# A change to a kernel

A Trainium2 kernel in Tile for eight cores. Each change is traced through the code before it is run; then its result is given, and at the end why.

## The inputs

From the reference program:

~~~python
kernel_name = 'mk_seq_postln_d1_jaxref_r4_43dfb8'
~~~

The reference program's inputs, by name, type and shape, before any split over the cores:

~~~text
L0_attn_x: bfloat16 [8, 1024, 256]
L0_attn_Wq: bfloat16 [256, 1024]
L0_attn_bq: bfloat16 [1024]
L0_attn_Wk: bfloat16 [256, 1024]
L0_attn_bk: bfloat16 [1024]
L0_attn_Wv: bfloat16 [256, 1024]
L0_attn_bv: bfloat16 [1024]
L0_attn_Wo: bfloat16 [1024, 256]
L0_attn_bo: bfloat16 [256]
L0_ffn_in_proj_w: bfloat16 [768, 256]
L0_ffn_in_proj_b: bfloat16 [768]
L0_ffn_out_proj_w: bfloat16 [256, 256]
L0_ffn_out_proj_b: bfloat16 [256]
L0_ffn_ln1_g: bfloat16 [256]
L0_ffn_ln1_b: bfloat16 [256]
L0_ffn_ln2_g: bfloat16 [256]
L0_ffn_ln2_b: bfloat16 [256]
L0_ffn_wg: bfloat16 [256, 8]
L0_ffn_w1: bfloat16 [8, 256, 1024]
L0_ffn_b1: bfloat16 [8, 1024]
L0_ffn_w2: bfloat16 [8, 1024, 256]
L0_ffn_b2: bfloat16 [8, 256]
~~~

## The kernel

This version passes the check below. Parts that the changes do not touch are left out, as marked.

~~~python
import ml_dtypes
import numpy as np
import concourse.bass as bass
from concourse import mybir
from concourse.kernels.custom_comms.operand import DstId, remote_transfer
from concourse.libnrt import PhysicalAddress, get_dma_mask_from_physical, logical_to_physical_core_id
BF = mybir.dt.bfloat16
F32 = mybir.dt.float32
I16 = mybir.dt.int16
ALU = mybir.AluOpType
AF = mybir.ActivationFunctionType
AX = mybir.AxisListType
NT = 8
GROUPS = [list(range(8))]
MESH = ("core_a", "core_b", "hbm")
MASK_LAG, RED_LAG = 3, 6
UNITS = [[(0, 0)], [(1, 0), (7, 56)], [(2, 0), (6, 48)], [(3, 0), (5, 40)], [(4, 0)]]
def input_shard_spec():
    return {
        "L0_attn_x": (None, MESH, None),
        "L0_ffn_w1": (MESH, None, None),
        "L0_ffn_b1": (MESH, None),
        "L0_ffn_w2": (MESH, None, None),
        "L0_ffn_b2": (MESH, None),
    }
def to_root(arm):
    first = arm.logical - arm.logical % 8
    phys = [logical_to_physical_core_id(first + r, arm.node_id_4, trn_type="TRN2") for r in range(8)]
    return arm.logical % 8, phys[0], [get_dma_mask_from_physical(p, phys[0]) for p in phys]
def _constants():
    p = np.arange(128)
# ... lines 32 to 45 left out
    c["iota8"] = np.tile(np.arange(8.0), (128, 1))
# ... lines 47 to 49 left out
    small["cmask"] = np.tile((np.arange(8)[None, :] < np.arange(8)[:, None]).reshape(1, 64), (8, 1))
    f = lambda d: {k: np.ascontiguousarray(np.asarray(v, dtype=np.float32)) for k, v in d.items()}
    return f(c), f(small)
def kernel(tc, ins, outs):
    nc = tc.nc
    out = outs[0]
    x_in = ins["L0_attn_x"]
    big, small = _constants()
    from contextlib import ExitStack
    es = ExitStack()
    with es:
        cst = es.enter_context(tc.sbuf_pool(name="cst", bufs=1))
        wk = es.enter_context(tc.sbuf_pool(name="wk", bufs=1))
        wpool = es.enter_context(tc.sbuf_pool(name="wpool", bufs=13))
        xpool = es.enter_context(tc.sbuf_pool(name="xpool", bufs=6))
        opool = es.enter_context(tc.sbuf_pool(name="opool", bufs=2))
        wk2 = es.enter_context(tc.sbuf_pool(name="wk2", bufs=2))
        ps_s = es.enter_context(tc.psum_pool(name="ps_s", bufs=2))
        ps_r = es.enter_context(tc.psum_pool(name="ps_r", bufs=1))
        ps_m = es.enter_context(tc.psum_pool(name="ps_m", bufs=2))
        def bass_split(v, o):
            return bass.AP(tensor=v.tensor, offset=v.offset, ap=[list(v.ap[0]), list(v.ap[1]), [o, 2], [1, 8]])
        live = [0]
        def acquire():
            while live[0] >= 2:
                yield 1
            live[0] += 1
        def release():
            live[0] -= 1
        def misc(shape, dtype, name):
            return ps_m.tile(shape, dtype, name=name, tag="misc")
# ... lines 81 to 84 left out
        W = cat.shape[1]
        ctab = nc.inline_tensor(np.ascontiguousarray(cat.astype(bf)), name="ctab")
        cbf = cst.tile([128, W], BF, name="cbf")
# ... lines 88 to 94 left out
        seg = cst.tile([128, 2, 512], BF, name="seg")
# ... lines 96 to 99 left out
        cf = cst.tile([128, 145], F32, name="cf")
        identf, iota8, nhalf, vonef = cf[:, 0:128], cf[:, 128:136], cf[:, 136:137], cf[:, 137:145]
        stab = nc.inline_tensor(np.concatenate([small["ltl"], small["ltd"], small["cmask"]], axis=1), name="stab")
        sm = cst.tile([8, 320], F32, name="sm")
        x1_all = cst.tile([128, NT, 256], BF, name="x1_all")
        y1_all = cst.tile([128, NT, 256], BF, name="y1_all")
        moe_all = cst.tile([128, NT, 256], BF, name="moe_all")
        scr = [t[:].rearrange("p j d -> p (j d)") for t in (x1_all, y1_all, moe_all)]
        XT = {}
        def load_x(j):
            XT[j] = xpool.tile([128, 256], BF, name="xt")
            for z in range(2):
                nc.sync.dma_start(XT[j][z * 64:(z + 1) * 64], x_in[z * 4:(z + 1) * 4].rearrange("l (n j) d -> j l n d", j=NT)[j])
        wq_p = cst.tile([128, 2, 1024], BF, name="wq_p")
        wk_p = cst.tile([128, 2, 1024], BF, name="wk_p")
        wv_p = cst.tile([128, 2, 1024], BF, name="wv_p")
        bqk = cst.tile([128, 2, 1024], BF, name="bqk")
# ... lines 117 to 123 left out
        bvr = wk.tile([8, 16, 8], BF, name="bvr")
        nc.sync.dma_start(bvr[:], ins["L0_attn_bv"][:].rearrange("(h b k) -> b h k", b=8, k=8))
        nc.sync.dma_start(cf[:], ftab[:, :])
        KBb = cst.tile([128, 2, 8, 2, 4, 8, 16], BF, name="KBb")
        KB = [KBb[:, i] for i in range(2)]
        QB = [cst.tile([128, 8, 2, 4, 64], BF, name=f"QB{i}") for i in range(2)]
        VB = [cst.tile([128, 8, 4, 2, 64], BF, name=f"VB{i}") for i in range(2)]
        kslot = wk.tile([128, 8, 16], BF, name="kslot")
        def init_blocks(i, eng):
            eng.memset(QB[i][:], 0.0)
            eng.memset(VB[i][:], 0.0)
            if i == 0:
                eng.tensor_copy(kslot[:], cs["kneg"].rearrange("p (h u) -> p h u", u=1).to_broadcast([128, 8, 16]))
            eng.tensor_copy(KB[i].rearrange("p g c a h e -> p (g c a) (h e)"),
                            kslot[:].rearrange("p (o h) e -> p o (h e)", o=1).to_broadcast([128, 64, 128]))
            eng.tensor_copy(VB[i][:].rearrange("p b g c m -> p (b g c) m")[:, :, 0:8],
                            cs["vone"].rearrange("p (o h) -> p o h", o=1).to_broadcast([128, 64, 8]))
# ... lines 141 to 146 left out
        bv_t = cst.tile([128, 8], BF, name="bv_t")
# ... lines 148 to 150 left out
        def late_inputs():
# ... lines 152 to 158 left out
            bqk2b = wk.tile([128, 4], BF, name="bqk2b")
# ... lines 160 to 165 left out
            wg_b = wk.tile([128, 2, 8], BF, name="wg_b")
# ... lines 167 to 172 left out
        wo_t = cst.tile([128, 8, 256], BF, name="wo_t")
        bias_rows = cst.tile([128, 3, 256], BF, name="bias_rows")
        bqk2 = cst.tile([128, 4], F32, name="bqk2")
        gb = cst.tile([128, 4, 256], BF, name="gb")
        wg_f = cst.tile([128, 2, 8], F32, name="wg_f")
        qz = [cst.tile([128, 4, 128], BF, name=f"qz{i}") for i in range(2)]
        vxs = [cst.tile([128, 4, 65], BF, name=f"vx{i}") for i in range(2)]
        oh_all = cst.tile([128, NT, 8], BF, name="oh_all")
        ohsum = cst.tile([128, NT + 1, 8], BF, name="ohsum")
        Ks = [nc.dram_tensor(f"Ks{j}", [8, 128, 128], BF) for j in range(NT)]
        Qs = [nc.dram_tensor(f"Qs{j}", [16, 128, 128], BF) for j in range(NT)]
        OHD = [nc.dram_tensor(f"OHD{j}", [8, 128], BF) for j in range(NT)]
        ND = [nc.dram_tensor(f"ND{j}", [16, 128, 128], BF) for j in range(NT)]
        w12_all = cst.tile([128, 8, 512], BF, name="w12_all")
        bb8 = cst.tile([8, 256], BF, name="bb8")
        def expert_weights():
            w1s = scr[0].rearrange("p (a f) -> p a f", a=2)
            nc.gpsimd.dma_start(w1s, ins["L0_ffn_w1"][0].rearrange("(a p) f -> p a f", p=128))
            w2s = scr[1].rearrange("p (a f) -> p a f", a=8)
            nc.gpsimd.dma_start(w2s, ins["L0_ffn_w2"][0].rearrange("(a p) f -> p a f", p=128))
            b1s = wk.tile([128, 8], BF, name="b1s")
            with nc.allow_non_contiguous_dma(reason="bias permutes"):
                nc.sync.dma_start(b1s[:], ins["L0_ffn_b1"][0].rearrange("(a p) -> p a", p=128))
            b2s = wk.tile([1, 256], BF, name="b2s")
            nc.sync.dma_start(b2s[:], ins["L0_ffn_b2"][:, :])
            w1T = scr[2].rearrange("p (a f) -> p a f", a=8)
            for q in range(4):
                pt = misc([128, 2, 2, 128], BF, "pt")
                for f in range(2):
                    for a in range(2):
                        nc.tensor.transpose(pt[:, f, a], w1s[:, a, (q * 2 + f) * 128:(q * 2 + f + 1) * 128], ident)
                nc.vector.tensor_copy(w1T[:, q * 2:q * 2 + 2], pt[:].rearrange("p f a d -> p f (a d)"))
            mine = wk.tile([128, 512], BF, name="mine")
            pw = misc([128, 2, 256], F32, "pw")
            for a in range(2):
                for f in range(8):
                    nc.tensor.matmul(pw[:, a], lhsT=w1T[:, f, a * 128:(a + 1) * 128], rhs=w2s[:, f], start=f == 0, stop=f == 7)
            nc.vector.tensor_copy(mine[:], pw[:].rearrange("p a d -> p (a d)"))
            pb = misc([1, 256], F32, "pb")
            for f in range(8):
                nc.tensor.matmul(pb[:], lhsT=b1s[:, f:f + 1], rhs=w2s[:, f], start=f == 0, stop=f == 7)
            bbm = wk.tile([1, 256], BF, name="bbm")
            nc.vector.tensor_tensor(out=bbm[:], in0=pb[:], in1=b2s[:], op=ALU.add)
            bb_all = wk.tile([1, 8, 256], BF, name="bb_all", tag="s4k")
            with tc.collective(replica_groups=GROUPS, shared_outs=[w12_all[:], bb_all[:]], sems=2) as cc:
                s0, s1 = cc.sems
                cc.remote_dma_broadcast_einops(w12_all[:], mine[:], remote_sem=s0, repeat="R p f -> S p R f")
                cc.remote_dma_broadcast_einops(bb_all[:], bbm[:], remote_sem=s1, repeat="R p f -> S p R f")
                cc.wait_inc(s0, 16, acquire=[w12_all[:]])
                cc.wait_inc(s1, 16, acquire=[bb_all[:]])
            bbd = nc.dram_tensor("bbd", [8, 256], BF)
            nc.sync.dma_start(bbd[:, :].rearrange("(o e) f -> o e f", o=1), bb_all[:])
            nc.sync.dma_start(bb8[:], bbd[:, :])
        winT = cst.tile([128, 2, 768], BF, name="winT")
        woutT = cst.tile([128, 2, 256], BF, name="woutT")
        def proj_weights():
            wi = wk.tile([128, 6, 256], BF, name="wi", tag="s4k")
            nc.gpsimd.dma_start(wi[:], ins["L0_ffn_in_proj_w"][:, :].rearrange("(a p) f -> p a f", p=128))
            for h in range(3):
                pt = misc([128, 2, 2, 128], BF, "pt")
                for a in range(2):
                    for d in range(2):
                        nc.tensor.transpose(pt[:, d, a], wi[:, h * 2 + a, d * 128:(d + 1) * 128], ident)
                nc.vector.tensor_scalar(out=winT[:, :, h * 256:(h + 1) * 256], in0=pt[:].rearrange("p d a f -> p d (a f)"),
                                        scalar1=0.125 if h == 0 else 1.0, scalar2=None, op0=ALU.mult)
            wo2 = wk.tile([128, 2, 256], BF, name="wo2", tag="t1")
            nc.gpsimd.dma_start(wo2[:], ins["L0_ffn_out_proj_w"][:, :].rearrange("(a p) f -> p a f", p=128))
            pt = misc([128, 2, 2, 128], BF, "pt")
            for a in range(2):
                for d in range(2):
                    nc.tensor.transpose(pt[:, d, a], wo2[:, a, d * 128:(d + 1) * 128], ident)
            nc.vector.tensor_copy(woutT[:], pt[:].rearrange("p d a f -> p d (a f)"))
        def transposed(src, name):
            yield from acquire()
            pt = misc([128, 2, 128], BF, name + "_pt")
            for a in range(2):
                nc.tensor.transpose(pt[:, a], src[:, a * 128:(a + 1) * 128], ident)
            yield 1
            t = (wk2 if name == "xT" else wk).tile([128, 2, 128], BF, name=name + "_T", tag=name + "_T")
            nc.vector.tensor_copy(t[:], pt[:])
            release()
            yield 2
            return t
        VT = {}
        def proj(xT, wt, ch):
            pp = misc([128, 512], F32, "pp")
            for a in range(2):
                nc.tensor.matmul(pp[:], lhsT=xT[:, a], rhs=wt[:, a, ch * 512:(ch + 1) * 512], start=a == 0, stop=a == 1)
            return pp
        def proj_evac(pp, which, dst, c):
            nc.vector.tensor_tensor(
                out=dst[:, 0:1024].rearrange("p (h c q) -> p h c q", h=8, c=2)[:, :, c],
                in0=pp[:].rearrange("p (h q) -> p h q", h=8),
                in1=bqk[:, which, c * 512:(c + 1) * 512].rearrange("p (h q) -> p h q", h=8), op=ALU.add)
        def stage_a(j):
            xT = yield from transposed(XT[j][:], "xT")
            kn = wk.tile([128, 1024], BF, name="kn")
            qm = wk.tile([128, 2048], BF, name="qm")
            kp = wk.tile([128, 1024], BF, name="kp", tag="kp")
            for c in range(2):
                yield from acquire()
                pp = proj(xT, wk_p, c)
                yield 1
                proj_evac(pp, 1, kn, c)
                release()
                yield 1
            (nc.scalar.copy if j == 0 else nc.gpsimd.tensor_copy)(
                kp[:].rearrange("p (s k b) -> p s b k", k=8, b=2), kn[:].rearrange("p (s b k) -> p s b k", k=8, b=2))
            nc.sync.dma_start(Ks[j][:, :, :].rearrange("h t e -> t h e"), kp[:].rearrange("t (h e) -> t h e", h=8))
            pmns = [wk.tile([128, 512], BF, name=f"pmn{i}") for i in range(2)]
            for c in range(2):
                yield from acquire()
                pp = proj(xT, wq_p, c)
                hs = slice(c * 512, (c + 1) * 512)
                nc.vector.tensor_tensor_scan(out=qm[:, 1024 + c * 512:1536 + c * 512], data0=seg[:, 0], data1=kn[:, hs], initial=-1e30, op0=ALU.add, op1=ALU.max)
                yield 1
                proj_evac(pp, 0, qm, c)
                release()
                yield 1
                nc.vector.tensor_tensor_scan(out=pmns[c][:], data0=seg[:, 1], data1=kn[:, hs], initial=1e30, op0=ALU.add, op1=ALU.min)
                yield 1
            for c in range(2):
                hs = slice(c * 512, (c + 1) * 512)
                pmx, pmn = qm[:, 1024 + c * 512:1536 + c * 512], pmns[c]
                nc.vector.tensor_tensor(out=pmx, in0=pmx, in1=qm[:, hs], op=ALU.mult)
                nc.vector.tensor_tensor(out=pmn[:], in0=pmn[:], in1=qm[:, hs], op=ALU.mult)
                nc.vector.tensor_tensor(out=pmx, in0=pmx, in1=pmn[:], op=ALU.max)
                yield 1
            nc.sync.dma_start(Qs[j][:, :, :].rearrange("h t e -> t h e"), qm[:].rearrange("t (h e) -> t h e", h=16))
            vt = wk2.tile([128, 2, 8, 8, 8], BF, name="vt")
            for bh in range(2):
                yield from acquire()
                pv = misc([128, 4, 128], F32, "pv")
                for b4 in range(4):
                    kb = bh * 4 + b4
                    for a in range(2):
                        nc.tensor.matmul(pv[:, b4], lhsT=wv_p[:, a, kb * 128:(kb + 1) * 128], rhs=xT[:, a], start=a == 0, stop=a == 1)
                yield 1
                for hf in range(2):
                    nc.vector.tensor_tensor(
                        out=vt[:, hf, bh * 4:bh * 4 + 4],
                        in0=pv[:].rearrange("p b (l g) -> p b g l", l=8)[:, :, hf * 8:hf * 8 + 8],
                        in1=bv_t[:, bh * 4:bh * 4 + 4].rearrange("p (b o u) -> p b o u", o=1, u=1).to_broadcast([128, 4, 8, 8]), op=ALU.add)
                release()
                VT[j] = vt
                yield 1
        def load_half(j, hf):
            i = (2 * j + hf) % 2
            kbv = KB[i].rearrange("(p x h) g c a e f -> x h p (g c a) e f", p=8, x=2)
            for h in range(8):
                nc.sync.dma_start(kbv[0, h][:, :, h, :],
                                  Ks[j][h].rearrange("(l g) (a e) -> l g a e", l=8, e=16)[:, hf * 8:hf * 8 + 8].rearrange("l g a e -> l (g a) e"))
            qeng = nc.scalar if j == 0 and hf == 0 else nc.sync
            for l in range(8):
                qeng.dma_start(QB[i][l * 16:(l + 1) * 16].rearrange("p g c t q -> p (g c) t q")[:, :, l % 4, :],
                               Qs[j][:, l * 16 + hf * 8:l * 16 + hf * 8 + 8, :].rearrange("h g (c q) -> h (g c) q", c=2))
        def build_v(j, hf, sc):
            vt = VT[j]
            for h in range(8):
                yield
                nc.gpsimd.tensor_scalar(
                    out=VB[sc][:].rearrange("p b g c m -> p b (g c) m")[:, :, :, 8 + h * 4:12 + h * 4],
                    in0=vt[:, hf, :, sc * 4:sc * 4 + 4].rearrange("p b g (c t) -> p b (g c) t", c=2),
                    scalar1=vonef[:, h:h + 1], scalar2=None, op0=ALU.mult)
        def score_buf(i, sc, u, hf):
            g0 = sc * 4
            wd = 64 if u < 4 else 32
            ps = ps_s.tile([128, 2, 512], F32, name="ps")
            for gg in range(2 if u < 4 else 4):
                g = g0 + hf * 2 + gg
                for kb, o in UNITS[u]:
# ... lines 344 to 351 left out
            w = wpool.tile([128, 2, 512], BF, name="w")
            nc.scalar.activation(w[:], ps[:], AF.Exp)
            return w
        def mask_buf(u, w):
            wd = 64 if u < 4 else 32
            v = w[:].rearrange("p r (t q) -> p (r t) q", q=wd)
            o = UNITS[u][-1][1]
            if o == 0:
                v = v[:, :, 0:8]
                m = cs["mmask"].rearrange("p (o q) -> p o q", o=1).to_broadcast([128, 1024 // wd, 8])
            else:
                v = bass_split(v, o)
                m = cs["mmask"].rearrange("p (o u q) -> p o u q", o=1, u=1).to_broadcast([128, 1024 // wd, 2, 8])
            nc.vector.tensor_tensor(out=v, in0=v, in1=m, op=ALU.min)
        def reduce_part(pr, sc, gp, u, wt):
            wd = 64 if u < 4 else 32
            for gg in range(2):
                g4 = gp * 2 + gg
                gi = gg if u < 4 else g4
                for kb, o in UNITS[u]:
                    n = 64 - 8 * kb
                    for c in range(2):
                        for r in range(2):
                            rhs = wt[r * 64:(r + 1) * 64, c, gi * 4 * wd:(gi + 1) * 4 * wd].rearrange("p (t q) -> p t q", t=4)[:, :, o:o + n]
                            nc.tensor.matmul(
                                pr[c * 64:(c + 1) * 64, r, gg * 256:(gg + 1) * 256].rearrange("p (t q) -> p t q", t=4)[:, :, 8 * kb:64],
                                lhsT=VB[sc][r * 64:(r + 1) * 64, kb, g4, c, :],
                                rhs=rhs, start=kb == 0 and gg == 0, stop=kb in (4, 7), skip_group_check=True, tile_position=(r * 64, c * 64))
        def evac(pr, sc, gp, o_t):
            ev = nc.scalar.copy if gp else nc.vector.tensor_copy
            gl = sc * 4 + gp * 2
            ev(o_t[:, :, gl:gl + 2].rearrange("p t g r q -> p r g t q"), pr[:].rearrange("p r (g t q) -> p r g t q", g=2, t=4))
        def reduce_super(sc, wl, o_t):
            pr = ps_r.tile([128, 2, 512], F32, name="pr")
# ... lines 386 to 395 left out
            pr = ps_r.tile([128, 2, 512], F32, name="pr")
# ... lines 397 to 404 left out
        def store_half(j, hf, o_t):
            o_f = o_t[:].rearrange("p t g r q -> p t (g r q)")
            nv = ND[j][:, :, :].rearrange("h (l g) e -> h l (g e)", l=8)[:, :, hf * 1024:(hf + 1) * 1024]
            for c in range(2):
                eng = nc.scalar if c and j == NT - 1 and hf == 1 else nc.sync
                eng.dma_start(nv[8:16, c * 4:c * 4 + 4], o_f[c * 64:c * 64 + 8])
                for t in range(4):
                    eng.dma_start(nv[0:8, c * 4 + t], o_f[c * 64 + 8 + t:c * 64 + 40 + t:4, t])
        def ln_stats(src, name):
            st = wk2.tile([128, 6], F32, name=name + "_st", tag="ln_st")
            nc.vector.bn_stats(st[:], src)
            mv = wk2.tile([128, 2], F32, name=name + "_mv", tag="ln_mv")
            nc.vector.bn_aggr(mv[:], st[:])
            rs = wk2.tile([128, 1], F32, name=name + "_rs", tag="ln_rs")
            nc.gpsimd.tensor_scalar(out=rs[:], in0=mv[:, 1:2], scalar1=1e-5, scalar2=None, op0=ALU.add)
            nc.gpsimd.tensor_tensor(out=rs[:], in0=rs[:], in1=nhalf, op=ALU.pow)
            return mv, rs
        def ln_apply(dst, src, mv, rs):
            nc.vector.tensor_scalar(out=dst, in0=src, scalar1=mv[:, 0:1], scalar2=rs[:], op0=ALU.subtract, op1=ALU.mult)
        def stage_b(j):
            nd = wk.tile([128, 16, 128], BF, name="nd")
            nc.sync.dma_start(nd[:], ND[j][:, :, :].rearrange("h t e -> t h e"))
            yield 8
            den, at = nd[:, 8:16], nd[:, 0:8]
            rc = wk.tile([128, 8, 128], BF, name="rc", tag="s2kb")
            tn = wk.tile([128, 8, 128], BF, name="tn", tag="kp")
            nc.vector.tensor_scalar(out=rc[:].bitcast(I16), in0=den.bitcast(I16), scalar1=-1.0, scalar2=float(0x7EF3), op0=ALU.mult, op1=ALU.add)
            for it in range(2):
                nc.vector.tensor_tensor(out=tn[:], in0=den, in1=rc[:], op=ALU.mult)
                yield 1
                nc.vector.tensor_scalar(out=tn[:], in0=tn[:], scalar1=-1.0, scalar2=2.0, op0=ALU.mult, op1=ALU.add)
                nc.vector.tensor_tensor(out=rc[:], in0=rc[:], in1=tn[:], op=ALU.mult)
                yield 1
            nc.vector.tensor_tensor(out=at, in0=at, in1=rc[:], op=ALU.mult)
            yield 3
            yield from acquire()
            pt = misc([128, 8, 128], BF, "at_pt")
            for h in range(8):
                nc.tensor.transpose(pt[:, h], at[:, h], ident)
            yield 1
            atT = wk.tile([128, 8, 128], BF, name="atT", tag="s2kb")
            nc.vector.tensor_copy(atT[:], pt[:])
            release()
            yield 2
            yield from acquire()
            po = misc([128, 256], F32, "po")
            for h in range(8):
                nc.tensor.matmul(po[:], lhsT=atT[:, h], rhs=wo_t[:, h], start=h == 0, stop=False)
            nc.tensor.matmul(po[:], lhsT=cs["row0"], rhs=bias_rows[:, 0], start=False, stop=True)
            yield 2
            t1 = wk.tile([128, 256], F32, name="t1")
            nc.vector.tensor_tensor(out=t1[:], in0=po[:], in1=XT[j][:], op=ALU.add)
            release()
            mv, rs = ln_stats(t1[:], "ln0")
            yield 4
            x1f = wk.tile([128, 256], F32, name="x1f")
            ln_apply(x1f[:], t1[:], mv, rs)
            nc.vector.tensor_copy(x1_all[:, j], x1f[:])
            yield 2
            x1T = yield from transposed(x1_all[:, j], "x1T")
            yield from acquire()
            pq = misc([128, 4, 128], F32, "pq")
            pqk = [pq[:, 0:2], pq[:, 2:4]]
            for z in range(2):
                for pr_ in range(2):
                    for a in range(2):
                        nc.tensor.matmul(pqk[z][:, pr_], lhsT=winT[:, a, z * 256 + pr_ * 128:z * 256 + (pr_ + 1) * 128], rhs=x1T[:, a], start=a == 0, stop=a == 1)
            yield 1
            qzt = qz[j % 2]
            bq = bqk2[:].rearrange("p (z r o) -> p z r o", z=2, o=1)
            for par in range(2):
                hs = slice(par * 64, par * 64 + 64)
                nc.vector.tensor_tensor(out=qzt[hs].rearrange("p (r e) t -> p r e t", e=2)[:, :, par], in0=pqk[0][hs],
                                        in1=bq[hs, 0].to_broadcast([64, 2, 128]), op=ALU.add)
            kx = wk.tile([128, 2, 128], BF, name="kx")
            nc.vector.tensor_tensor(out=kx[:], in0=pqk[1], in1=bq[:, 1].to_broadcast([128, 2, 128]), op=ALU.add)
            release()
            yield 2
            vx = vxs[j % 2]
            yield from acquire()
            pv = misc([128, 256], F32, "pv2")
            for a in range(2):
                nc.tensor.matmul(pv[:], lhsT=x1T[:, a], rhs=winT[:, a, 512:768], start=a == 0, stop=False)
            nc.tensor.matmul(pv[:], lhsT=cs["row0"], rhs=bias_rows[:, 1], start=False, stop=True)
            yield 1
            nc.vector.tensor_copy(vx[:, :, 0:64], pv[:].rearrange("p (h q) -> p h q", h=4))
            release()
            yield from acquire()
            pS = misc([128, 4, 128], F32, "pS")
            nc.tensor.matmul(pS[:], lhsT=ident, rhs=cs["amask"].rearrange("p (o i) -> p o i", o=1).to_broadcast([128, 4, 128]), start=True, stop=False, skip_group_check=True)
            for h in range(4):
                nc.tensor.matmul(pS[:, h], lhsT=qzt[:, h], rhs=kx[:, h // 2], start=False, stop=True, skip_group_check=True)
            yield 1
            rm = wk2.tile([128, 4], F32, name="rm")
            nc.vector.reduce_max(rm[:], pS[:], axis=AX.X)
            ms = wk.tile([128, 4, 128], F32, name="ms", tag="s2kb")
# ... lines 501 to 503 left out
            pe = wk.tile([128, 4, 128], BF, name="pe")
            nc.scalar.activation(pe[:], ms[:], AF.Exp)
            yield 2
            yield from acquire()
            pt = misc([128, 4, 128], BF, "pe_pt")
            for h in range(4):
                nc.tensor.transpose(pt[:, h], pe[:, h], ident)
            yield 1
            peT = wk.tile([128, 4, 128], BF, name="peT")
            nc.vector.tensor_copy(peT[:], pt[:])
            release()
            yield 3
            yield from acquire()
            pa = misc([128, 4, 65], F32, "pa")
            for h in range(4):
                nc.tensor.matmul(pa[:, h], lhsT=peT[:, h], rhs=vx[:, h], start=True, stop=True)
            yield 1
            ri = wk2.tile([128, 4], F32, name="ri")
            nc.vector.reciprocal(ri[:], pa[:, :, 64])
            ob = wk.tile([128, 256], BF, name="ob")
            nc.vector.tensor_tensor(out=ob[:].rearrange("p (h q) -> p h q", h=4), in0=pa[:, :, 0:64],
                                    in1=ri[:].rearrange("p (h o) -> p h o", o=1).to_broadcast([128, 4, 64]), op=ALU.mult)
            release()
            yield 3
            oT = yield from transposed(ob[:], "oT")
            yield from acquire()
            pj = misc([128, 256], F32, "pj")
            for a in range(2):
                nc.tensor.matmul(pj[:], lhsT=oT[:, a], rhs=woutT[:, a], start=a == 0, stop=False)
            nc.tensor.matmul(pj[:], lhsT=cs["row0"], rhs=bias_rows[:, 2], start=False, stop=True)
            yield 1
            t2 = wk.tile([128, 256], F32, name="t2")
            nc.vector.tensor_tensor(out=t2[:], in0=pj[:], in1=x1f[:], op=ALU.add)
            release()
            mv, rs = ln_stats(t2[:], "ln1")
            yield 4
            y1f = wk.tile([128, 256], F32, name="y1f")
            nc.vector.scalar_tensor_tensor(out=t2[:], in0=t2[:], scalar=mv[:, 0:1], in1=gb[:, 0], op0=ALU.subtract, op1=ALU.mult)
            nc.vector.scalar_tensor_tensor(out=y1f[:], in0=t2[:], scalar=rs[:], in1=gb[:, 1], op0=ALU.mult, op1=ALU.add)
            nc.gpsimd.tensor_copy(y1_all[:, j], y1f[:])
            yield 3
            yield from acquire()
            pt = misc([128, 2, 128], F32, "y1_pt")
            for a in range(2):
                nc.tensor.transpose(pt[:, a], y1f[:, a * 128:(a + 1) * 128], identf)
            yield 1
            y1T = wk.tile([128, 2, 128], F32, name="y1T")
            nc.vector.tensor_copy(y1T[:], pt[:])
            release()
            y1Tb = wk.tile([128, 2, 128], BF, name="y1Tb")
            nc.gpsimd.tensor_copy(y1Tb[:], y1T[:])
            yield 3
            yield from acquire()
            pg = misc([128, 8], F32, "pg")
            for a in range(2):
                nc.tensor.matmul(pg[:], lhsT=y1T[:, a], rhs=wg_f[:, a], start=a == 0, stop=a == 1)
            yield 2
            lg = wk2.tile([128, 8], F32, name="lg")
            nc.vector.tensor_copy(lg[:], pg[:])
            release()
            mx = wk2.tile([128, 8], F32, name="mx")
            ix = wk2.tile([128, 8], mybir.dt.uint32, name="ix")
            nc.vector.max(mx[:], lg[:])
            nc.vector.max_index(out=ix[:], in_max=mx[:], in_values=lg[:])
            ixf = wk2.tile([128, 1], F32, name="ixf")
            nc.vector.tensor_copy(ixf[:], ix[:, 0:1])
            oh = oh_all[:, j]
            nc.vector.tensor_scalar(out=oh, in0=iota8, scalar1=ixf[:], scalar2=None, op0=ALU.is_equal)
            nc.vector.tensor_tensor(out=ohsum[:, j + 1], in0=ohsum[:, j], in1=oh, op=ALU.add)
            ls = wk2.tile([128, 8], F32, name="ls")
            nc.vector.tensor_scalar(out=ls[:], in0=lg[:], scalar1=mx[:, 0:1], scalar2=None, op0=ALU.subtract)
            yield 2
            ex = wk2.tile([128, 8], F32, name="ex")
            gs = wk2.tile([128, 1], F32, name="gs")
            nc.scalar.activation(ex[:], ls[:], AF.Exp, accum_out=gs[:])
            yield from acquire()
            pt = misc([8, 128], BF, "oh_pt")
            nc.tensor.transpose(pt[:], oh, ident)
            if j == NT - 1:
                yield from acquire()
                cap_counts()
            yield 2 if j < NT - 1 else 0
            ohT = wk.tile([8, 128], BF, name="ohT")
            nc.vector.tensor_copy(ohT[:], pt[:])
            release()
            gate = wk2.tile([128, 1], F32, name="gate")
            ym = wk.tile([128, 2, 8, 128], BF, name="ym", tag="s4k")
            if j < NT - 2:
                nc.vector.reciprocal(gate[:], gs[:])
                mb = wk.tile([128, 8, 128], BF, name="mb", tag="s2k")
                nc.sync.dma_start(OHD[j][:, :], ohT[:])
                nc.sync.dma_start(mb[:], OHD[j][:, :].rearrange("(o e) t -> o e t", o=1).to_broadcast([128, 8, 128]))
                yield 10
                for a in range(2):
                    nc.vector.tensor_tensor(out=ym[:, a], in0=mb[:], in1=y1Tb[:, a].rearrange("p (o t) -> p o t", o=1).to_broadcast([128, 8, 128]), op=ALU.mult)
                    yield 1
                yield 3
            else:
                om = wk.tile([8, 8, 128], BF, name="om", tag="s2k")
# ... lines 603 to 607 left out
                for eh in range(2):
                    yield from acquire()
                    pb = misc([128, 4, 128], F32, "pbc")
                    nc.tensor.matmul(pb[:], lhsT=ones8[:], rhs=om[:, eh * 4:eh * 4 + 4], start=True, stop=True)
# ... lines 612 to 614 left out
                    release()
                    if j == NT - 1 and eh == 0:
                        cap_sums()
                yield 1
            if j == NT - 1:
                yield from acquire()
                cap_keep()
            yield from acquire()
            py = misc([128, 256], F32, "py")
            for e in range(8):
                for a in range(2):
                    nc.tensor.matmul(py[:], lhsT=ym[:, a, e], rhs=w12_all[:, e, a * 256:(a + 1) * 256], start=e == 0 and a == 0, stop=False)
                if e == 3:
                    yield 1
            nc.tensor.matmul(py[:], lhsT=ohT[:], rhs=bb8[:], start=False, stop=True)
            yield 2
            if j < NT - 1:
                nc.vector.tensor_scalar(out=moe_all[:, j], in0=py[:], scalar1=gate[:], scalar2=None, op0=ALU.mult)
                release()
                done_b.add(j)
            else:
                fin["py"], fin["gate"] = py, gate
        for _ in stage_a(0):
            pass
        load_half(0, 0)
        for j in range(1, 3):
            load_x(j)
# ... lines 642 to 645 left out
        cmask = wk.tile([8, 8], F32, name="cmask_t")
        nc.vector.tensor_copy(cmask[:], sm[:, bass.ds(256 + pid * 8, 8)])
        ones8 = wk.tile([8, 128], BF, name="ones8")
        nc.gpsimd.memset(ones8[:], 1.0)
        done_b, fin = set(), {}
        sta, stb = [], []
        red, vq, masks = [], [], []
        slot = [0]
        def at_slot(t, gen):
            while slot[0] < t:
                yield
            yield from gen
        def advance(q):
            while q:
                if next(q[0], "end") == "end":
                    q.pop(0)
                    continue
                return
        def flush_masks(keep):
            while len(masks) > keep:
                mask_buf(*masks.pop(0))
        def step(lst, slow=0):
            for it in list(lst):
                while it[1] <= slot[0]:
                    d = next(it[0], "end")
                    if d == "end":
                        lst.remove(it)
                        break
                    it[1] = slot[0] + (1 if slot[0] > 36 * (NT - 1) + 4 else max(d, slow))
        def pump():
            slot[0] += 1
            advance(red)
            advance(vq)
            step(stb)
            step(sta, 2)
        def finish(j, hf, o_t):
            store_half(j, hf, o_t)
            if hf == 1 and j < NT - 1:
                stb.append([stage_b(j), slot[0] + 4])
            yield
        def main_loop():
# ... lines 687 to 691 left out
            for j in range(NT):
                for hf in range(2):
                    i = (2 * j + hf) % 2
                    o_t = opool.tile([128, 4, 8, 2, 64], BF, name="o_t")
                    for sc in range(2):
                        wl = []
                        for n, (u, gp) in enumerate([(0, 0), (1, 0), (2, 0), (3, 0), (4, 0), (0, 1), (1, 1), (2, 1), (3, 1)]):
# ... lines 699 to 701 left out
                            flush_masks(MASK_LAG)
                            if n == 0 and sc == 0 and hf == 0:
                                if 3 <= j + 2 < NT:
                                    load_x(j + 2)
                                if j == 0:
                                    sta.append([stage_a(1), slot[0] + 1])
                                load_half(j, 1)
                            if n == 3 and sc == 0 and hf == 1 and j + 1 < NT:
                                while sta:
                                    sta[0][1] = 0
                                    step(sta)
                                load_half(j + 1, 0)
                                if j + 2 < NT:
                                    sta.append([stage_a(j + 2), slot[0] + 2])
                            if n == 6 and 1 <= k and k + 1 < len(nxt):
                                vq.append(build_v(*nxt[k + 1]))
                            if n == 0:
                                red.append(at_slot(slot[0] + 3 + RED_LAG, reduce_super(sc, wl, o_t)))
                            pump()
                        k += 1
                    red.append(finish(j, hf, o_t))
            flush_masks(0)
            while red:
                advance(red)
        call = wk.tile([8, 8, 8], F32, name="call")
        ta = wk.tile([8, 2, 8], F32, name="ta")
        keep = wk.tile([128, 2, NT], F32, name="keep")
        PIECES = [(0, 2), (2, 4), (4, 6), (6, 8)]
# ... lines 730 to 733 left out
        def cap_counts():
            pc = misc([8, 8], F32, "pc")
            nc.tensor.matmul(pc[:], lhsT=cs["sell"], rhs=ohsum[:, NT], start=True, stop=True)
            cnt = wk.tile([8, 8], F32, name="cnt")
            nc.vector.tensor_copy(cnt[:], pc[:])
            release()
            cc = fin["cc"]
            cc.remote_dma_broadcast_einops(call[:], cnt[:], remote_sem=cc.sems[0], repeat="R p f -> S p R f")
            cc.wait_inc(cc.sems[0], 16, acquire=[call[:]])
        def cap_sums():
            nc.vector.reduce_sum(ta[:, 0], call[:].rearrange("p r e -> p e r"), axis=AX.X)
            cm2 = wk.tile([8, 8, 8], F32, name="cm2")
            nc.vector.tensor_tensor(out=cm2[:], in0=call[:], in1=cmask[:].rearrange("p (r o) -> p r o", o=1).to_broadcast([8, 8, 8]), op=ALU.mult)
            nc.vector.reduce_sum(ta[:, 1], cm2[:].rearrange("p r e -> p e r"), axis=AX.X)
        def cap_keep():
# ... lines 749 to 752 left out
            bse = wk.tile([128, 8], F32, name="bse")
            nc.vector.tensor_copy(bse[:], pbase[:])
            release()
            ob = wk.tile([128, NT, 8], F32, name="ohbase")
            nc.vector.tensor_tensor(out=ob[:], in0=ohsum[:, 0:NT], in1=bse[:].rearrange("p (o e) -> p o e", o=1).to_broadcast([128, NT, 8]), op=ALU.add)
            nc.vector.tensor_tensor(out=ob[:], in0=ob[:], in1=oh_all[:], op=ALU.mult)
            loc = wk.tile([128, NT], F32, name="loc")
            nc.vector.reduce_sum(loc[:], ob[:], axis=AX.X)
            nc.vector.tensor_scalar(out=keep[:, 0], in0=loc[:], scalar1=1024.0, scalar2=None, op0=ALU.is_lt)
            nc.vector.tensor_scalar(out=keep[:, 1], in0=loc[:], scalar1=1024.0, scalar2=None, op0=ALU.is_ge)
        def bc(ap, w):
            return ap.rearrange("p (o d) -> p o d", o=1).to_broadcast([128, w, 256])
        def rstd(mv, w, name):
            rs = wk2.tile([128, 4], F32, name=name, tag="f_rs")
            nb = wk2.tile([128, 4], F32, name=name + "n", tag="f_nb")
            nc.gpsimd.tensor_scalar(out=rs[:, 0:w], in0=mv[:, 0:w, 1], scalar1=1e-5, scalar2=None, op0=ALU.add)
            nc.gpsimd.tensor_tensor(out=rs[:, 0:w], in0=rs[:, 0:w], in1=nhalf.to_broadcast([128, w]), op=ALU.pow)
            nc.gpsimd.tensor_scalar(out=nb[:, 0:w], in0=mv[:, 0:w, 0], scalar1=-1.0, scalar2=None, op0=ALU.mult)
            nc.gpsimd.tensor_tensor(out=nb[:, 0:w], in0=nb[:, 0:w], in1=rs[:, 0:w], op=ALU.mult)
            return rs, nb
        def both_ends(a, b):
            w = b - a
            for j in range(a, b):
                while j not in done_b:
                    yield
            u1, u0, x1, y1 = moe_all[:, a:b], drop[:, a:b], x1_all[:, a:b], y1_all[:, a:b]
            nc.vector.tensor_tensor(out=u1, in0=u1, in1=y1, op=ALU.add)
            nc.vector.tensor_tensor(out=xb[:, a:b], in0=x1, in1=bc(gb[:, 3], w), op=ALU.add)
            yield
            for src, name in (((u1, y1), "f2"), ((u1, u0), "f3")):
                st = wk2.tile([128, 4, 6], F32, name=name + "_st", tag="f_st")
                mv = wk2.tile([128, 4, 2], F32, name=name + "_mv", tag="f_mv")
# ... lines 785 to 802 left out
        def choose(j):
            nc.scalar.activation(drop[:, j], drop[:, j], AF.Copy, scale=keep[:, 1, j:j + 1])
            nc.vector.scalar_tensor_tensor(out=x1_all[:, j], in0=moe_all[:, j], scalar=keep[:, 0, j:j + 1], in1=drop[:, j], op0=ALU.mult, op1=ALU.add)
        def gather(z):
            a, b = PIECES[z]
            cc = fin["cc"]
            src = x1_all[:, a:b].rearrange("p j d -> p (j d)")
            for arm in tc.SwitchCoreId([mybir.EngineType.Pool], n=512):
                rank, root, masks = to_root(arm)
                pa = PhysicalAddress.from_phys(root)
                cc.remote_dma_fused([remote_transfer(dst_ids=[DstId(rid=pa.rid, pnc=pa.pnc)], dma_engine_mask=masks[rank],
                                                     remote_sem=cc.sems[1 + z].sem, src=src, dst=every[:, z, rank])])
                if rank == 0:
                    cc.wait_inc(cc.sems[1 + z], sum(bin(m).count("1") for m in masks), acquire=[every[:, z]])
        def last_tile():
            j = NT - 1
            py, gate = fin["py"], fin["gate"]
            u = wk.tile([128, 256], F32, name="uf", tag="t2")
            v = wk.tile([128, 256], F32, name="vf", tag="t1")
            gk = wk2.tile([128, 1], F32, name="gk")
# ... lines 823 to 864 left out
        def store(z):
            for l in range(8):
                eng = nc.sync if l % 2 else nc.scalar
                eng.dma_start(out[l].rearrange("(r n z f) d -> z n r (f d)", n=16, r=8, z=4)[z], every[l * 16:(l + 1) * 16, z])
# ... lines 869 to 876 left out
~~~

## The check

Each version is built for the chip and then run in the instruction-level simulator with its race detector on. The run must end, and the outputs must be finite and agree with the reference within bounds. A version can fail by a data race, a semaphore race, a deadlock, NaN or inf, wrong values, a read of memory that it has not written, or a refusal by the build. The simulator fills memory that was never written with NaN and refuses most reads of bytes that still belong to an earlier tile. Tile gives a tile its slot at its first write; tiles of one tag take their slots in the order in which the code first writes them, while other ready work may be reordered; a deadlock over slots is found when the kernel is built.

## Change 1, to the kernel above

~~~diff
--- before.py
+++ after.py
@@ -193,7 +193,7 @@
             b1s = wk.tile([128, 8], BF, name="b1s")
             with nc.allow_non_contiguous_dma(reason="bias permutes"):
                 nc.sync.dma_start(b1s[:], ins["L0_ffn_b1"][0].rearrange("(a p) -> p a", p=128))
-            b2s = wk.tile([1, 256], BF, name="b2s")
+            b2s = wk.tile([1, 256], BF, name="b2s", tag="ob")
             nc.sync.dma_start(b2s[:], ins["L0_ffn_b2"][:, :])
             w1T = scr[2].rearrange("p (a f) -> p a f", a=8)
             for q in range(4):
@@ -202,7 +202,7 @@
                     for a in range(2):
                         nc.tensor.transpose(pt[:, f, a], w1s[:, a, (q * 2 + f) * 128:(q * 2 + f + 1) * 128], ident)
                 nc.vector.tensor_copy(w1T[:, q * 2:q * 2 + 2], pt[:].rearrange("p f a d -> p f (a d)"))
-            mine = wk.tile([128, 512], BF, name="mine")
+            mine = wk.tile([128, 512], BF, name="mine", tag="t2")
             pw = misc([128, 2, 256], F32, "pw")
             for a in range(2):
                 for f in range(8):
@@ -211,7 +211,7 @@
             pb = misc([1, 256], F32, "pb")
             for f in range(8):
                 nc.tensor.matmul(pb[:], lhsT=b1s[:, f:f + 1], rhs=w2s[:, f], start=f == 0, stop=f == 7)
-            bbm = wk.tile([1, 256], BF, name="bbm")
+            bbm = wk.tile([1, 256], BF, name="bbm", tag="kx")
             nc.vector.tensor_tensor(out=bbm[:], in0=pb[:], in1=b2s[:], op=ALU.add)
             bb_all = wk.tile([1, 8, 256], BF, name="bb_all", tag="s4k")
             with tc.collective(replica_groups=GROUPS, shared_outs=[w12_all[:], bb_all[:]], sems=2) as cc:
@@ -426,7 +426,7 @@
             nc.sync.dma_start(nd[:], ND[j][:, :, :].rearrange("h t e -> t h e"))
             yield 8
             den, at = nd[:, 8:16], nd[:, 0:8]
-            rc = wk.tile([128, 8, 128], BF, name="rc", tag="s2kb")
+            rc = wk.tile([128, 8, 128], BF, name="rc")
             tn = wk.tile([128, 8, 128], BF, name="tn", tag="kp")
             nc.vector.tensor_scalar(out=rc[:].bitcast(I16), in0=den.bitcast(I16), scalar1=-1.0, scalar2=float(0x7EF3), op0=ALU.mult, op1=ALU.add)
             for it in range(2):
@@ -476,7 +476,7 @@
                 hs = slice(par * 64, par * 64 + 64)
                 nc.vector.tensor_tensor(out=qzt[hs].rearrange("p (r e) t -> p r e t", e=2)[:, :, par], in0=pqk[0][hs],
                                         in1=bq[hs, 0].to_broadcast([64, 2, 128]), op=ALU.add)
-            kx = wk.tile([128, 2, 128], BF, name="kx")
+            kx = wk.tile([128, 2, 128], BF, name="kx", tag="kx")
             nc.vector.tensor_tensor(out=kx[:], in0=pqk[1], in1=bq[:, 1].to_broadcast([128, 2, 128]), op=ALU.add)
             release()
             yield 2
@@ -520,7 +520,7 @@
             yield 1
             ri = wk2.tile([128, 4], F32, name="ri")
             nc.vector.reciprocal(ri[:], pa[:, :, 64])
-            ob = wk.tile([128, 256], BF, name="ob")
+            ob = wk.tile([128, 256], BF, name="ob", tag="ob")
             nc.vector.tensor_tensor(out=ob[:].rearrange("p (h q) -> p h q", h=4), in0=pa[:, :, 0:64],
                                     in1=ri[:].rearrange("p (h o) -> p h o", o=1).to_broadcast([128, 4, 64]), op=ALU.mult)
             release()
@@ -532,7 +532,7 @@
                 nc.tensor.matmul(pj[:], lhsT=oT[:, a], rhs=woutT[:, a], start=a == 0, stop=False)
             nc.tensor.matmul(pj[:], lhsT=cs["row0"], rhs=bias_rows[:, 2], start=False, stop=True)
             yield 1
-            t2 = wk.tile([128, 256], F32, name="t2")
+            t2 = wk.tile([128, 256], F32, name="t2", tag="t2")
             nc.vector.tensor_tensor(out=t2[:], in0=pj[:], in1=x1f[:], op=ALU.add)
             release()
             mv, rs = ln_stats(t2[:], "ln1")
@@ -593,7 +593,7 @@
                 mb = wk.tile([128, 8, 128], BF, name="mb", tag="s2k")
                 nc.sync.dma_start(OHD[j][:, :], ohT[:])
                 nc.sync.dma_start(mb[:], OHD[j][:, :].rearrange("(o e) t -> o e t", o=1).to_broadcast([128, 8, 128]))
-                yield 10
+                yield 8
                 for a in range(2):
                     nc.vector.tensor_tensor(out=ym[:, a], in0=mb[:], in1=y1Tb[:, a].rearrange("p (o t) -> p o t", o=1).to_broadcast([128, 8, 128]), op=ALU.mult)
                     yield 1
@@ -664,20 +664,21 @@
         def flush_masks(keep):
             while len(masks) > keep:
                 mask_buf(*masks.pop(0))
-        def step(lst, slow=0):
+        def step(lst, budget=99, slow=0):
             for it in list(lst):
-                while it[1] <= slot[0]:
+                while it[1] <= slot[0] and budget > 0:
                     d = next(it[0], "end")
                     if d == "end":
                         lst.remove(it)
                         break
-                    it[1] = slot[0] + (1 if slot[0] > 36 * (NT - 1) + 4 else max(d, slow))
+                    budget -= 1
+                    it[1] = slot[0] + max(d, slow)
+            return budget
         def pump():
             slot[0] += 1
             advance(red)
             advance(vq)
-            step(stb)
-            step(sta, 2)
+            step(sta, step(stb, 2 + slot[0] % 2), 2)
         def finish(j, hf, o_t):
             store_half(j, hf, o_t)
             if hf == 1 and j < NT - 1:
~~~

### Trace

1. The diff in order.
 - `b2s` moves to tag `ob`, `mine` to tag `t2`, and `bbm` to tag `kx`, all in `wk` (bufs=1).
 - `rc` leaves tag `s2kb` for a tag of its own.
 - `kx`, `ob` and `t2` in `stage_b` get explicit tags equal to their names.
 - `yield 10` before the `ym` products becomes `yield 8`.
 - `step` gains `budget` as its second parameter, returns what remains, and loses the fast branch for `slot[0] > 36 * (NT - 1) + 4`.
 - `pump` gives `stb` a budget of 2 or 3, and `sta` receives the remainder with slow=2.

2. Space per partition. `rc` is 8*128*2 = 2048 bytes in a new slot. The slots that go are `b2s` (512), `mine` (1024) and `bbm` (512), together 2048. `t2` is 256*4 = 1024, `kx` 2*128*2 = 512 and `ob` 512, so no shared slot grows. `s2kb` still holds `atT` and `ms`, each 2048. The net is zero.

3. Could the shared tags form a cycle? `expert_weights` contains no yield, so its instructions are traced as one run. Its call is in a part left out, but it writes weights into `scr`, which are `x1_all`, `y1_all` and `moe_all`. A correct call therefore precedes `nc.vector.tensor_copy(x1_all[:, j], x1f[:])` of `stage_b(0)`. In `stage_b`, `kx`, `ob` and `t2` are all first written after that copy. So in each of the three tags the expert tile comes first, and its readers are traced before the `stage_b` tile's write. The chain `b2s` -> `bbm` -> broadcast needs no later tile, so no cycle forms.

4. Could `t2` of tile 0 overwrite `mine` while the broadcast still reads it? The readers of `mine` and `bbm` are `cc.remote_dma_broadcast_einops(w12_all[:], mine[:], ...)` and its twin. `cc.wait_inc(s0, 16, ...)` counts arrivals on this core, and by itself does not prove that this core's sends to the others have finished reading. What protects the source is the release of the tile, which depends on all accessors, the sending DMA among them. The Trainium skill (DMA) says that a full completion count means that the data has landed, so a release on that count covers the source reads. The printed lines name `mine` and `bbm` as plain operands, so their accesses are visible for tracking. What remains is whether the builder waits for the local completion of a remote send; no printed line denies it.

5. `b2s` is read by one vector add into `bbm`, long before `ob`. Each stage tile is fully written before it is read: `kx[:]`, `ob[:]` and `t2[:]` are whole-tile outputs. A one-partition predecessor leaves nothing that is read. `u` in `last_tile` already had tag `t2`, and its first write follows every `stage_b` tile in that tag.

6. `rc` alone: it is written from `den.bitcast(I16)`, updated twice, and last read in `tensor_tensor(out=at, in0=at, in1=rc[:])`. The next tile's `rc` comes about 36 slots later. `atT` no longer waits for `rc`, and it reads `pt`, not `rc`, so nothing depended on the shared slot.

7. `step` with arguments. `step(sta)` in `main_loop` gets budget 99 and slow 0, as needed by its drain loop. `step(sta, step(stb, 2 + slot[0] % 2), 2)` evaluates the inner call first, so `stb` goes ahead of `sta`. The old positional `step(sta, 2)` is replaced in the printed text; calls in the ending are left out. An odd slot gives 3 advances and an even slot 2. A budget of 0 skips the items without changing `it[1]`, so they run in a later slot.

8. Does `yield 0` in the last tile loop for ever? In `step`, `max(0, 0)` would leave the due time at the current slot, so the while loop would call the generator again at once while budget is left; the next statement makes progress. A blocked `acquire` yields 1, so it leaves the loop. The double `acquire` of tile 7 takes both places and then `cap_counts` releases one, so it ends.

9. Overlap of `stage_b` generators. The printed yields sum to about 81 slots for a middle tile (83 before), against 36 slots per tile, so about three run together. `list(lst)` is walked oldest first, so an older tile is never starved of budget by a younger one. Check tags with one buffer: `x1f` lives from about 24 to 48, and the next tile writes it at about 60. `ms` lives about 34 to 36, and the next `atT` comes at about 54. `ym` lives about 75 to 81, far from the next tile's use. A tight budget delays the younger tile, so spacing widens rather than shrinks.

10. Could the drain `while sta: sta[0][1] = 0; step(sta)` spin for ever? It does not step `stb`, so it would spin if two `stage_b` generators each held a `misc` place at slot 36j+21. `finish` comes at roughly 36j+46, depending on yields of `reduce_super` that are left out, and the generator starts four slots later. At the drain the tiles are then near their times 7, 43 and 79. At 7 nothing is held. At 79 `py` is held (78 to 81). Near 43 the printed timeline has `pa` released at 41 and the `oT` transpose acquired at 44. So one holder is expected, and `stage_a` still gets the second place. The margin is small, and the omitted yields near `ms` could shift it; no certain double hold follows.

11. Is `stage_a` starved? It has about 18 yields, due every second slot. `stage_b` advances average about 1.3 per slot plus `acquire` retries, against a budget of 2.5, so some remains. Any leftover is finished by the drain before `load_half(j + 1, 0)`, so `Ks`, `Qs` and `VT` are traced as written before use.

12. `yield 8` only moves the trace point of the `ym` products and of what follows them. `mb` is written by the DMA from `OHD` and read afterwards, and Tile's dependency orders that whatever the slot count. Removing the fast tail likewise changes only when instructions are traced; `done_b` still guards `both_ends`.

13. Weighing. No certain fault was found. The riskiest new access is `t2` over `mine` after the remote broadcast, closed by the release that depends on the sending DMA. The second risk is the drain loop with two held places, which the estimated times do not show. The forecast is that the version passes, with a residual chance of a hang in the build.

Verdict before the run: it passes the check (chance of passing: 69 in 100).

### Result

The version deadlocked.

~~~text
concourse.bass_interp.DeadlockException: Deadlock detected!
Tile x1f_12247 (needed by I-12248, InstTensorScalarPtr from kernel.py::423) is waiting for a slot of tag 'x1f' (without tag= or offset=, a tile's tag is its name) of pool 'wk' (bufs=1); all of that tag's slots are held by x1f_11912.
If the tiles on a line above must be live at the same time, raise bufs= for their tag or give some of them another tag.
Core 0, ins I-12249, InstTensorCopy from kernel.py::462 deadlocked waiting for instruction I-12248, InstTensorScalarPtr from kernel.py::423 to complete in instruction I-12249
Core 0, ins I-12254, InstMatmult from kernel.py::249 deadlocked waiting for instruction I-12249, InstTensorCopy from kernel.py::462 to complete in instruction I-12254
Core 0, ins I-12255, InstMatmult from kernel.py::249 deadlocked waiting for instruction I-12249, InstTensorCopy from kernel.py::462 to complete in instruction I-12255
Core 0, ins I-12255, InstMatmult from kernel.py::249 deadlocked waiting for instruction I-12254, InstMatmult from kernel.py::249 to start in instruction I-12255
Core 0, ins I-12257, InstTensorCopy from kernel.py::252 deadlocked waiting for instruction I-12249, InstTensorCopy from kernel.py::462 to start in instruction I-12257
Core 0, ins I-12258, InstTensorTensor from kernel.py::801 deadlocked waiting for instruction I-12257, InstTensorCopy from kernel.py::252 to start in instruction I-12258
Core 0, ins I-12259, InstTensorTensor from kernel.py::802 deadlocked waiting for instruction I-12258, InstTensorTensor from kernel.py::801 to complete in instruction I-12259
Core 0, ins I-12261, InstTensorCopy from kernel.py::252 deadlocked waiting for instruction I-12255, InstMatmult from kernel.py::249 to complete in instruction I-12261
Core 0, ins I-12261, InstTensorCopy from kernel.py::252 deadlocked waiting for instruction I-12254, InstMatmult from kernel.py::249 to complete in instruction I-12261
Core 0, ins I-12261, InstTensorCopy from kernels/tile_own_4
~~~

## Trying a fix

The message says that `x1f_12247`, written by I-12248 (line 423, `ln_apply`), waits for the one `x1f` slot held by `x1f_11912`. I-12249 is the copy into `x1_all`; the cut list ends at I-12261. A tile writes `x1f` about 24 slots after its start and last reads it, in the `t2` add, at about 48. Spacing must therefore exceed 24. `finish` starts tile 6 near slot 266, while tile 7 is likely appended by the left-out ending near 288, after the 288 pumps. Step 9 assumed 36 throughout. The removed branch past slot 256 made each yield one slot: `x1f` after 10 yields, `t2` after about 25, so 15 slots sufficed. Removing it set off the fault. The repair must restore that pace; doing so in `step` covers every single-buffer tag, unlike a second `x1f` buffer.

~~~diff
--- before.py
+++ after.py
@@ -673,5 +673,5 @@
                         break
                     budget -= 1
-                    it[1] = slot[0] + max(d, slow)
+                    it[1] = slot[0] + (1 if slot[0] > 36 * (NT - 1) + 4 else max(d, slow))
             return budget
         def pump():
~~~

Tile 6 is then about 22 yields in when tile 7 starts, and reads `x1f` well before tile 7 has made its 10 yields. The budget, tags and `yield 8` stay, and space is unchanged. The last `stage_a` drain comes near slot 237, before the branch acts. The risk is a budget of 2 shared by tiles 5, 6 and 7, but the oldest goes first, so only the youngest is delayed. The left-out ending is the remaining doubt. Chance of passing: 85 in 100.

The patched version passed the check.

The pass confirms that the removed tail pace set off the deadlock; it does not prove the tile pair, whose start rests on left-out lines, and the patched version was not run on a chip. The patch cures the fault. It gives up one part of the change, the uniform pace after slot 256. The try's "must restore that pace" is too strict: appending tile 7 later should also serve, though it was not run. By the printed yields tile 5 ends near slot 284, so it hardly shares tile 7's budget.

## Why change 1 failed

The rule is that of a tag with one buffer, stated by `bufs=1` in the code: a younger tile's first write waits for the release of the older tile, and so for the older tile's last reader. If that reader is traced after the write and needs something that waits behind it, in an engine's queue or for a slot of another tag, neither can go on. The messages show transposes and copies waiting behind the younger tile's write; the list is cut before any link back to the older tile's reader. By the times estimated above, the wide spacing protected the earlier tiles, and the shortened delays at the end protected the last pair.

On a chip. The build stops while the instructions are being ordered, so no program exists and nothing reaches a chip.

The trace in hindsight. Step 9 failed: "`x1f` lives from about 24 to 48, and the next tile writes it at about 60." It assumed 36 slots between all tiles. `if hf == 1 and j < NT - 1` leaves tile 7 to start otherwise. The exact start lies in omitted lines, but the printed lines showed the danger. Step 6's "about 36 slots later" made the same assumption, without harm for the short-lived `rc`. Two smaller times in step 9 are also off: by the printed yields the next `atT` comes at 52, not 54, and `ym` is first written at 73, not 75.

Step 9 was right that `list(lst)` serves the older tile first, and a budget of at least 2 reaches the two oldest in every slot. Its "spacing widens rather than shrinks" is too general: a tile held back as the younger of one pair is the older of the next, and then keeps its slot longer.

Step 12 dismissed the fast tail as changing "only when instructions are traced". That order decides whether a younger tile's write in a `bufs=1` tag is traced before the older tile's last read. The patched version passes with that one expression restored, and with the budget, the tags and `yield 8` as the change had them.

Step 11's 1.3 advances per slot is high: the printed middle tile has 38 yields over 81 slots, and about 1.1 advances per slot at a spacing of 36. Step 10 looked for a hang only in the drain loop and `misc`.

To carry over. When a change alters the delays of interleaved generators, recount for each single-buffer tag the slots from its write to its last read against the smallest gap between two tiles' starts, the last tile's included. Trace order is part of correctness there, since a younger write traced before the older tile's last read can deadlock.
